# A change to a kernel

A Trainium2 kernel in raw Bass. Each change is traced through the code before it is run; then its result is given, and at the end why.

## The inputs

From the reference program:

~~~python
kernel_name = 'mk_seq_postln_d1_jaxref_r8_38e36b'
~~~

The reference program's inputs, by name, type and shape:

~~~text
L0_attn_x: float32 [32, 256, 128]
L0_attn_in_proj_w: float32 [512, 128]
L0_attn_in_proj_b: float32 [512]
L0_attn_conv_w: float32 [256, 1, 4]
L0_attn_conv_b: float32 [256]
L0_attn_A_log: float32 [256, 16]
L0_attn_B_param: float32 [256, 16]
L0_attn_C_param: float32 [256, 16]
L0_attn_log_dt: float32 [256]
L0_attn_out_proj_w: float32 [128, 256]
L0_attn_out_proj_b: float32 [128]
L0_ffn_shared_w1: float32 [256, 128]
L0_ffn_shared_w2: float32 [128, 256]
L0_ffn_expert_w1: float32 [8, 256, 128]
L0_ffn_expert_w2: float32 [8, 128, 256]
L0_ffn_router_w: float32 [8, 128]
L0_ffn_ln_gamma: float32 [128]
L0_ffn_ln_beta: float32 [128]
~~~

## The kernel

This version passes the check below. Parts that the changes do not touch are left out, as marked.

~~~python
from contextlib import ExitStack
import concourse.bass as bass
from concourse import mybir
F32 = mybir.dt.float32
I32 = mybir.dt.int32
ALU = mybir.AluOpType
ACT = mybir.ActivationFunctionType
AX = mybir.AxisListType
P = 128
BATCH, SEQ, DM = 32, 256, 128
TOK = BATCH * SEQ
DI = 256
NH = DI // P
NST = 16
L = 32
CH = SEQ // L
NC = BATCH * CH
NI = 32
TAPS = 4
BLK = 512
NBLK = TOK // BLK
BB = BLK // SEQ
CB = BLK // L
TB = BLK // P
NT = TOK // P
NE = 8
FF = 256
FH = FF // P
ROW = DM + 1
HALVES = 2
HB = NBLK // HALVES
HT = NT // HALVES
ST = HT + NE
SLOT_TILES = HALVES * ST
PADW = SEQ + TAPS - 1
EPS = 1e-5
RING = 16
LOAD = 4
YR = 8
FILL = ST // 2
def build(nc, xT, x, in_wT, in_w_nat, in_b, conv_w, conv_b, a_log, b_par, c_par, log_dt, out_wT, out_b,
          sw1, sw2, ew1, ew2, routerT, gamma, beta, out):
    sorted_rows = nc.dram_tensor("sorted_rows", (SLOT_TILES * P, ROW), F32).ap()
    routed_out = nc.dram_tensor("routed_out", (TOK + SLOT_TILES * P, DM), F32).ap()
# ... lines 45 to 48 left out
    with ExitStack() as ctx:
        def sb(name, shape, dt=F32):
            return ctx.enter_context(nc.sbuf_tensor(name, shape, dt))
        def sem(name):
            return ctx.enter_context(nc.semaphore(name))
        bank = [ctx.enter_context(nc.psum_tensor(f"bank{n}", [P, 512], F32)) for n in range(8)]
# ... lines 55 to 64 left out
        hT = o_reg[:, :].rearrange("p (k n) -> p k n", n=BLK)
        xn = e_reg[:, :].rearrange("p (t d) -> p t d", d=DM)
        def halved(b):
            return b[:, 0:NC].rearrange("p (a c) -> p a c", a=HALVES)
# ... lines 69 to 83 left out
        w_rt = sb("w_rt", [P, NE])
# ... lines 85 to 104 left out
        half_neg = sb("half_neg", [P, 2 * TB])
        logits = sb("logits", [P, NE, NT])
        w_tap3 = logits[:, 0:4, :].rearrange("p e t -> p (e t)")
        top_p = sb("top_p", [P, NT])
        slot = sb("slot", [P, NT], I32)
        tile_expert = sb("tile_expert", [P, SLOT_TILES], I32)
        sc = u_reg
        dt_ = sc[:, 0:2]
# ... lines 113 to 131 left out
        GW = (1 + NE) * FF
# ... lines 133 to 143 left out
        route_scratch = [o_reg[:, (NBLK - 4) * BLK:], work[:, 0:2048]]
        rt = [[scr[:, 256 * n:256 * (n + 1)].rearrange("p (e t) -> p e t", e=NE) for n in range(4)] for scr in route_scratch]
        lead_mask = late[:, 1536:1792].rearrange("p (e t) -> p e t", e=NE)
        tri = late[:, 1792:1920]
        ones = late[:, 1920:2048]
        w8 = work[:, 7168:7176]
        one8 = work[:, 7176:7184]
        h1 = [[u_reg[:, v0 + 128 + 512 * (2 * r + h):v0 + 640 + 512 * (2 * r + h)] for h in range(FH)] for r in range(2)]
        zt = [z_rows[:, m, :] for m in range(RING)]
        ids = sb("ids", [P, RING], I32)
        hb = [work[:, 128 * r:128 * r + 128] for r in range(4)]
        w1s = [work[:, 512 + 256 * r:768 + 256 * r] for r in range(4)]
        ab = [work[:, 1536 + 256 * r:1792 + 256 * r] for r in range(4)]
        yt = [work[:, 2560 + 128 * r:2688 + 128 * r] for r in range(YR)]
        yb = [work[:, 3584 + 512 * r:4096 + 512 * r].rearrange("p (j d) -> p j d", j=TB) for r in range(4)]
        ob = [work[:, 5632 + 512 * r:6144 + 512 * r].rearrange("p (j d) -> p j d", j=TB) for r in range(3)]
        fill = work[:, 2048:2048 + FILL * ROW].rearrange("p (j w) -> p j w", w=ROW)
        S = {n: sem(n) for n in (
            "params_in", "consts", "tb_act", "tb_dve", "w3_s", "w3_t", "w3_c", "a_tmp", "a_add", "tb_zero", "tb_zero_dve", "tb_place_act", "tb_place_dve", "tb_place_pool",
            "xT_in0", "xT_in1", "a_x1", "a_mm", "a_evac", "a_conv", "a_silu", "a_tr",
            "b_s", "b_y", "b_h", "b_d0", "b_evac",
            "x_in0s", "x_in1s", "x_in2s", "outb_in", "c_u", "cT_in0", "cT_in1", "c_x2", "c_gate", "c_ytr", "c_mul_p", "c_mul_v", "c_xb", "c_out", "c_r",
            "c_st", "c_ag", "c_rs", "c_xn", "c_z", "c_zt", "c_hT", "c_l", "c_lg",
            "r_dve", "r_exp", "r_pe", "r_cst", "fill_in", "unused", "scat0", "scat1",
            "w_in", "w_q", "w_t", "w_c", "s_up", "s_act", "s_dn", "s_add",
            "d_in0", "d_in1", "d_in2", "d_in3", "d_t", "d_h", "d_w", "d_id", "d_up", "d_act", "d_o", "d_y",
            *(f"d_sc{m}" for m in range(8)), "e_in0", "e_in1", "e_in2", "e_in3", "e_y", "e_st", "e_ag", "e_rs", "e_n",
            "e_out0", "e_out1", "e_out2")}
        NPAR = 13
        block = ctx.enter_context(nc.Block())
        @block.sync
        def _(sp):
            for dst, src in ((w_in[:, :], in_wT), (in_b_sb, in_b), (conv_w_sb, conv_w), (conv_b_sb, conv_b),
                             (logdt, log_dt), (alog, a_log), (bpar, b_par), (cpar, c_par),
                             (w_out[:, :, :], out_wT), (w_rt[:, :], routerT), (gam, gamma), (bet, beta), (w_nat, in_w_nat)):
                sp.dma_start(dst, src).then_inc(S["params_in"], 16)
            for k in range(NBLK):
                if k >= 2:
                    sp.wait_ge(S["a_mm"], k - 1)
                sp.dma_start(xT_sb[k % 2], xT[:, k * BLK:(k + 1) * BLK]).then_inc(S[f"xT_in{k % 2}"], 16)
            for k in range(NBLK):
                if k < 2:
                    sp.wait_ge(S["a_mm"], NBLK - 1 + k)
                else:
                    sp.wait_ge(S["c_x2"], k - 1)
                sp.dma_start(xT_sb[k % 2], xT[:, k * BLK:(k + 1) * BLK]).then_inc(S[f"cT_in{k % 2}"], 16)
                if k == 0:
                    sp.wait_ge(S["tb_place_pool"], 8)
                if k >= 3:
                    sp.wait_ge(S["c_r"], k - 2)
                sp.dma_start(x_in[k % 3], x_tiles[k]).then_inc(S[f"x_in{k % 3}s"], 16)
            sp.wait_ge(S["c_ytr"], NH * NBLK)
            n1 = nat1.rearrange("p (e h d) -> p e h d", h=FH, d=DM)
            n2 = nat2.rearrange("p (e f) -> p e f", f=FF)
            sp.dma_start(n1[:, 0, :, :], sw1.rearrange("(h p) d -> p h d", p=P)).then_inc(S["w_in"], 16)
            for e in range(NE):
                sp.dma_start(n1[:, 1 + e, :, :], ew1[e].rearrange("(h p) d -> p h d", p=P)).then_inc(S["w_in"], 16)
            sp.dma_start(n2[:, 0, :], sw2).then_inc(S["w_in"], 16)
            sp.dma_start(n2[:, 1:, :], ew2.rearrange("e d f -> d e f")).then_inc(S["w_in"], 16)
            def take(k):
                if k % HB == 0:
                    for m in range(YR):
                        sp.wait_ge(S[f"d_sc{m}"], 16 * (ST // YR) * (k // HB + 1))
                if k >= 4:
                    sp.wait_ge(S["e_n"], TB * (k - 3))
                sp.dma_start(yb[k % 4], routed_tiles[k]).then_inc(S[f"e_in{k % 4}"], 16)
            def give(k):
                sp.wait_ge(S["e_n"], TB * (k + 1))
                sp.dma_start(out_tiles[k], ob[k % 3]).then_inc(S[f"e_out{k % 3}"], 16)
            for g in range(SLOT_TILES // LOAD):
                if g * LOAD % ST == 0:
                    sp.wait_ge(S[f"scat{g * LOAD // ST}"], 16 * HT)
                if g >= RING // LOAD:
                    sp.wait_ge(S["d_t"], (g - RING // LOAD + 1) * LOAD)
                    sp.wait_ge(S["d_id"], g - RING // LOAD + 1)
                at = (g * LOAD) % RING
                half, tile = divmod(g * LOAD, ST)
                sp.dma_start(z_rows[:, at:at + LOAD, :], sorted_slots[half, :, tile:tile + LOAD, :])\
                    .then_inc(S[f"d_in{g % 4}"], 16)
                if g == E_GROUP:
                    for k in range(4):
                        take(k)
                if g >= E_GROUP + 2:
                    give(g - E_GROUP - 2)
                    take(g - E_GROUP + 2)
            for k in range(SLOT_TILES // LOAD - E_GROUP - 2, NBLK):
                give(k)
                if k + 4 < NBLK:
                    take(k + 4)
            for r in range(3):
                sp.wait_ge(S[f"e_out{r}"], 16 * ((NBLK + 2 - r) // 3))
        @block.tensor
        def _(pe):
# ... lines 237 to 240 left out
            for h in range(NH):
                last = nc.tensor.transpose(bank[7][:, h * P:(h + 1) * P], w_nat[:, h, :], ident[:, :])
            last.then_inc(S["w3_t"], 1)
            for k in range(NBLK):
                pe.wait_ge(S[f"xT_in{k % 2}"], 16 * (k // 2 + 1))
# ... lines 246 to 248 left out
                for h in range(NH):
                    mm(bank[2 * (k % 2) + h][:, :], w_in[:, h * P:(h + 1) * P], xT_sb[k % 2],
                       start=True, stop=True).then_inc(S["a_x1"], 1)
                if k == 0:
                    pe.wait_ge(S["w3_c"], 1)
                for h in range(NH):
                    last = mm(bank[4 + 2 * (k % 2) + h][:, :], w_tap3[:, h * P:(h + 1) * P], xT_sb[k % 2],
                              start=True, stop=True)
                last.then_inc(S["a_mm"], 1)
            pe.wait_ge(S["tb_place_act"], 8)
            pe.wait_ge(S["tb_place_dve"], 8)
# ... lines 260 to 262 left out
            def chunk_states(i, r, peel):
                if not peel:
                    pe.wait_ge(S["b_h"], i - 1)
                for h in range(NH):
                    last = mm(halved(bank[4 + r]), enter[:, h, bass.ds(i, 1), :].rearrange("p a m -> p (a m)"),
                              u_all[:, :, h, i, :],
                              start=(h == 0), stop=(h == NH - 1))
                last.then_inc(S["b_s"], 1)
            def outputs(i, r, peel, then):
                if not peel:
                    pe.wait_ge(S["b_evac"], (i - 1) * 2)
                for h in range(NH):
                    mm(halved(bank[2 * r + h]), toep[:, h, bass.ds(i, 1), :].rearrange("p a m -> p (a m)"),
                       u_all[:, :, h, i, :], start=True, stop=False)
                then()
                pe.wait_ge(S["b_h"], i + 1)
                hv = states[r].rearrange("p (b c) -> p b c", c=CH)
                for h in range(NH):
                    ov = bank[2 * r + h][:, 0:NC].rearrange("p (b c) -> p b c", c=CH)
                    last = mm(ov[:, :, 1:CH], leave[:, h, bass.ds(i, 1), :].rearrange("p a m -> p (a m)"),
                              hv[:, :, 0:CH - 1], start=False, stop=True)
                last.then_inc(S["b_y"], 1)
            chunk_states(0, 0, True)
            outputs(0, 0, True, lambda: chunk_states(1, 1, True))
            outputs(1, 1, True, lambda: chunk_states(2, 0, False))
            for j in range(1, NI // 2 - 1):
                outputs(j * 2, 0, False, lambda: chunk_states(j * 2 + 1, 1, False))
# ... lines 290 to 292 left out
            def x2(k):
                pe.wait_ge(S[f"cT_in{k % 2}"], 16 * (k // 2 + 1))
                if k:
                    pe.wait_ge(S["c_gate"], NH * k)
                else:
                    pe.wait_ge(S["b_evac"], 2 * NI)
                for h in range(NH):
                    last = mm(bank[h][:, :], w_in[:, DI + h * P:DI + (h + 1) * P], xT_sb[k % 2], start=True, stop=True)
                last.then_inc(S["c_x2"], 1)
            def project(k):
                pe.wait_ge(S["c_mul_p"], k + 1)
                pe.wait_ge(S["c_mul_v"], k + 1)
                if k >= 2:
                    pe.wait_ge(S["c_r"], k - 1)
                for j in range(TB):
                    for h in range(NH):
                        last = mm(bank[2 + k % 2][:, j * P:(j + 1) * P], yT[k % 3][h].rearrange("p (m j) -> p j m", j=TB)[:, j, :],
                                  w_out[:, h, :], start=(h == 0), stop=(h == NH - 1))
                last.then_inc(S["c_out"], 1)
            def turn_z(k):
                pe.wait_ge(S["c_z"], TB * (k + 1))
                if k >= 2:
                    pe.wait_ge(S["c_hT"], k - 1)
                for j in range(TB):
                    last = nc.tensor.transpose(bank[4 + k % 2][:, j * P:(j + 1) * P], z_rows[:, TB * k + j, 0:DM],
                                               ident[:, :])
                last.then_inc(S["c_zt"], 1)
            def route(k):
                pe.wait_ge(S["c_hT"], k + 1)
                if k:
                    pe.wait_ge(S["c_lg"], k)
                for j in range(TB):
                    last = mm(bank[6][:, NE * j:NE * (j + 1)], hT[:, k, j * P:(j + 1) * P], w_rt[:, :],
                              start=True, stop=True)
                last.then_inc(S["c_l"], 1)
            def count(a):
                pe.wait_ge(S["r_dve"], a * R_LAST + R_HOT)
                mm(bank[7][:, 0:256], tri, rt[a][0].rearrange("p e t -> p (e t)"), start=True, stop=True)
                mm(bank[7][:, 256:512], ones, rt[a][0].rearrange("p e t -> p (e t)"), start=True,
                   stop=True).then_inc(S["r_pe"], 1)
            x2(0)
            x2(1)
            for k in range(NBLK + 4):
                if k < NBLK:
                    project(k)
                if k == R_AT + 1:
                    count(0)
                if k + 2 < NBLK:
                    x2(k + 2)
                if 3 <= k < NBLK + 3:
                    turn_z(k - 3)
                if k >= 4:
                    route(k - 4)
            count(1)
            tv = tern[:, :]
            for g in range(9):
                pe.wait_ge(S["w_q"], 14)
                if g >= 2:
                    pe.wait_ge(S["w_c"], g - 1)
                for m in range(4):
                    n = 4 * g + m
                    last = nc.tensor.transpose(bank[2 + g % 2][:, m * P:(m + 1) * P], tv[:, n * P:(n + 1) * P], ident[:, :])
                last.then_inc(S["w_t"], 1)
            pe.wait_ge(S["w_c"], 9)
            def up(k):
                if k >= 2:
                    pe.wait_ge(S["s_act"], FH * (k - 1))
                for h in range(FH):
                    last = mm(bank[2 * (k % 2) + h][:, :], w1T[:, h * P:(h + 1) * P], hT[:, k, :], start=True, stop=True)
                last.then_inc(S["s_up"], 1)
            def down(k):
                pe.wait_ge(S["s_act"], FH * (k + 1))
                if k >= 2:
                    pe.wait_ge(S["s_add"], k - 1)
                for j in range(TB):
                    for h in range(FH):
                        last = mm(bank[4 + k % 2][:, j * P:(j + 1) * P], h1[k % 2][h][:, j * P:(j + 1) * P],
                                  w2T[:, h * P:(h + 1) * P], start=(h == 0), stop=(h == FH - 1))
                last.then_inc(S["s_dn"], 1)
            up(0)
            for k in range(NBLK):
# ... lines 374 to 377 left out
            pe.wait_ge(S["s_add"], NBLK)
            pe.wait_ge(S["r_dve"], HALVES * R_LAST)
            def turn(j):
                pe.wait_ge(S[f"d_in{j // LOAD % 4}"], 16 * (j // RING + 1))
                if j >= 2:
                    pe.wait_ge(S["d_h"], j - 1)
                nc.tensor.transpose(bank[j % 2][:, 0:P], zt[j % RING][:, 0:DM], ident[:, :]).then_inc(S["d_t"], 1)
            def expert_up(j):
                pe.wait_ge(S["d_h"], j + 1)
                pe.wait_ge(S["d_w"], j + 1)
                if j >= 2:
                    pe.wait_ge(S["d_act"], j - 1)
                for h in range(FH):
                    last = mm(bank[2 + j % 2][:, h * P:(h + 1) * P], w1s[j % 4][:, h * P:(h + 1) * P], hb[j % 4],
                              start=True, stop=True)
                last.then_inc(S["d_up"], 1)
            def expert_down(j):
                e = pe.value_load(tile_expert[0:1, j:j + 1], min_val=0, max_val=NE - 1)
                pe.wait_ge(S["d_act"], j + 1)
                if j >= 2:
                    pe.wait_ge(S["d_y"], j - 1)
                for h in range(FH):
                    last = mm(bank[4 + j % 2][:, 0:DM], ab[j % 4][:, h * P:(h + 1) * P],
                              w2T[:, bass.ds(e * FF + (FF + h * P), DM)], start=(h == 0), stop=(h == FH - 1))
                last.then_inc(S["d_o"], 1)
            for j in range(SLOT_TILES + 4):
                if j < SLOT_TILES:
# ... lines 405 to 410 left out
        def _(act):
# ... lines 412 to 417 left out
            def evac(k):
                if k >= 2:
                    act.wait_ge(S["a_conv"], 4 * (k - 1))
                    act.wait_ge(S["a_tmp"], NH * (k - 1))
                for h in range(NH):
                    act.wait_ge(S["a_x1"], NH * k + h + 1)
                    af(x1p[k % 2][h][:, :, TAPS - 1:], bank[2 * (k % 2) + h][:, :].rearrange("p (b t) -> p b t", b=BB),
                       ACT.Identity, bias=in_b_sb[:, h:h + 1]).then_inc(S["a_evac"], 1)
            def first_tap(k):
                act.wait_ge(S["a_evac"], NH * (k + 1))
                if k:
                    act.wait_ge(S["a_add"], NH * k)
                for h in range(NH):
                    af(tmp[h].rearrange("p (b t) -> p b t", b=BB), x1p[k % 2][h][:, :, 0:SEQ], ACT.Copy,
                       scale=conv_w_sb[:, h, 0:1]).then_inc(S["a_tmp"], 1)
# ... lines 433 to 453 left out
            def b_evac(i, r):
                act.wait_ge(S["b_y"], i + 1)
                for h in range(NH):
                    af(u_all[:, :, h, bass.ds(i, 1), :].rearrange("p a x c -> p a (x c)"), halved(bank[2 * r + h]),
                       ACT.Copy).then_inc(S["b_evac"], 1)
# ... lines 459 to 461 left out
            def gates(k):
                act.wait_ge(S["c_x2"], k + 1)
                if k >= 2:
                    act.wait_ge(S["c_mul_p"], k - 1)
                    act.wait_ge(S["c_mul_v"], k - 1)
                elif k == 0:
                    act.wait_ge(S["b_y"], NI)
                    act.wait_ge(S["fill_in"], 16 * (SLOT_TILES // FILL))
                for h in range(NH):
                    af(gate[k % 2][h], bank[h][:, :], ACT.Silu, bias=in_b_sb[:, 2 + h:3 + h]).then_inc(S["c_gate"], 1)
            def norm_T(k):
                act.wait_ge(S["c_zt"], k + 1)
                if k == NBLK - 4:
                    act.wait_ge(S["r_dve"], R_LAST)
                af(hT[:, k, :], bank[4 + k % 2][:, :], ACT.Identity, bias=bet, scale=gam).then_inc(S["c_hT"], 1)
            def ffn_norm(k):
                act.wait_ge(S["c_xn"], TB * (k + 1))
                if k == 0:
                    act.wait_ge(S["r_cst"], 8)
                for j in range(TB):
                    af(z_rows[:, TB * k + j, 0:DM], xn[:, TB * k + j, :], ACT.Copy,
                       scale=rsd[k % 2][:, 1, j:j + 1]).then_inc(S["c_z"], 1)
            gates(0)
            gates(1)
# ... lines 486 to 492 left out
            for g in range(9):
                act.wait_ge(S["w_t"], g + 1)
                both = u_reg[:, 2 * GW:4 * GW]
                af(both[:, 512 * g:512 * (g + 1)], bank[2 + g % 2][:, :], ACT.Copy).then_inc(S["w_c"], 1)
            act.wait_ge(S["r_dve"], HALVES * R_LAST)
            af(logits[:, :, :], logits[:, :, :], ACT.Exp).then_inc(S["r_exp"], 1)
            for k in range(NBLK):
                act.wait_ge(S["s_up"], k + 1)
# ... lines 501 to 504 left out
            def d_norm(j):
                act.wait_ge(S["d_t"], j + 1)
                if j >= 4:
                    act.wait_ge(S["d_up"], j - 3)
                af(hb[j % 4], bank[j % 2][:, 0:P], ACT.Identity, bias=bet, scale=gam).then_inc(S["d_h"], 1)
            def d_silu(j):
                act.wait_ge(S["d_up"], j + 1)
                if j >= 4:
                    act.wait_ge(S["d_o"], j - 3)
                af(ab[j % 4], bank[2 + j % 2][:, 0:FF], ACT.Silu).then_inc(S["d_act"], 1)
            def e_norm(k):
                act.wait_ge(S["e_rs"], k + 1)
                if k >= 3:
                    act.wait_ge(S[f"e_out{k % 3}"], 16 * (k // 3))
                for j in range(TB):
                    af(ob[k % 3][:, j, :], yb[k % 4][:, j, :], ACT.Identity, bias=rs[k % 2][:, 3, j:j + 1],
                       scale=rs[k % 2][:, 1, j:j + 1]).then_inc(S["e_n"], 1)
            for j in range(SLOT_TILES + 2):
                if j < SLOT_TILES:
                    d_norm(j)
                if j >= 2:
                    d_silu(j - 2)
                if j >= E_AT + 2 and (j - E_AT - 2) % 4 == 0 and (j - E_AT - 2) // 4 < HB - 1:
                    e_norm((j - E_AT - 2) // 4)
            for k in range(HB - 1, NBLK):
                e_norm(k)
        @block.vector
        def _(dve):
            v = nc.vector
            n_tb = [0]
            def table(ins):
                ins.then_inc(S["tb_dve"], 1)
                n_tb[0] += 1
            def settled():
                dve.wait_ge(S["tb_dve"], n_tb[0])
            v.memset(toep, 0.0).then_inc(S["tb_zero_dve"], 1)
            v.memset(enter, 0.0).then_inc(S["tb_zero_dve"], 1)
            dve.wait_ge(S["params_in"], 16 * NPAR)
            for h in range(NH):
                v.tensor_scalar(w_nat[:, h, :], w_nat[:, h, :], conv_w_sb[:, h, TAPS - 1:TAPS], None,
                                ALU.mult).then_inc(S["w3_s"], 1)
            table(v.tensor_tensor(tap_bias, in_b_sb[:, 0:NH], conv_w_sb[:, :, TAPS - 1], ALU.mult))
            dve.wait_ge(S["tb_act"], 2)
            dtb = dt_.rearrange("p (h a) -> p h a", a=1).broadcast_to([P, NH, NST])
            table(v.tensor_tensor(a_, aexp, dtb, ALU.mult))
            table(v.tensor_tensor(db, bpar, dtb, ALU.mult))
# ... lines 551 to 553 left out
            def wide(ap):
                return ap.rearrange("p h n -> p (h n)").rearrange("p (m a) -> p m a", a=1).broadcast_to([P, NH * NST, L])
            def times(ap):
                return ap.rearrange("p (a t) -> p a t", a=1).broadcast_to([P, NH * NST, L])
            def flat(ap):
                return ap.rearrange("p h n t -> p (h n) t")
            table(v.tensor_tensor(flat(pw_r), wide(a_), times(t_rev), ALU.mult))
            table(v.tensor_tensor(flat(pw_f), wide(a_), times(t_fwd), ALU.mult))
            dve.wait_ge(S["tb_act"], 3)
            table(v.tensor_tensor(tap_bias, tap_bias, conv_b_sb, ALU.add))
            table(v.tensor_tensor(flat(esrc), flat(pw_r), wide(db), ALU.mult))
            table(v.tensor_tensor(flat(ksrc), flat(pw_r), wide(wk), ALU.mult))
# ... lines 566 to 571 left out
            for h in range(NH):
                table(v.tensor_reduce(kpad[:, h, 0:L], ksrc[:, h, :, :].rearrange("p n t -> p t n"), AX.X, ALU.add))
                table(v.transpose(etr[:, h, :, :].rearrange("p n i -> p (n i)"), esrc[:, h, :, :].rearrange("p n t -> p (n t)")))
                table(v.transpose(otr[:, h, :, :].rearrange("p t i -> p (t i)"), osrc[:, h, :, :].rearrange("p t s -> p (t s)")))
# ... lines 576 to 587 left out
            def conv(k):
# ... lines 589 to 591 left out
                for n, tap in enumerate((2, 1)):
                    for h in range(NH):
# ... lines 594 to 599 left out
                        v.scalar_tensor_tensor(out=av, in0=x1p[k % 2][h][:, :, tap:tap + SEQ],
                                               scalar=conv_w_sb[:, h, tap:tap + 1], in1=prev, op0=ALU.mult,
                                               op1=ALU.add).then_inc(S["a_conv"], 1)
            def spread(k):
                dve.wait_ge(S["a_silu"], NH * (k + 1))
                if k == 0:
                    dve.wait_ge(S["tb_place_dve"], 8)
                    dve.wait_ge(S["tb_place_act"], 8)
                for h in range(NH):
                    v.transpose(u_all[:, k // HB, h, :, CB * (k % HB):CB * (k % HB + 1)].rearrange("p i c -> p c i"),
                                acc[k % 3][h].rearrange("p (c t) -> p c t", t=L)).then_inc(S["a_tr"], 1)
            conv(0)
# ... lines 612 to 615 left out
            def scan(i, r, peel):
                dve.wait_ge(S["b_s"], i + 1)
                dve.wait_ge(S["b_d0"], i + 1)
                if not peel:
                    dve.wait_ge(S["b_y"], i - 1)
                v.tensor_tensor_scan(states[r], decay_row[r], bank[4 + r][:, 0:NC], 0.0, ALU.mult,
                                     ALU.add).then_inc(S["b_h"], 1)
            scan(0, 0, True)
            scan(1, 1, True)
            with dve.Fori(1, NI // 2) as j:
                scan(j * 2, 0, False)
                scan(j * 2 + 1, 1, False)
            def gather(k, h):
                v.transpose(yT[k % 3][h].rearrange("p (c t) -> p c t", t=L),
                            u_all[:, k // HB, h, :, CB * (k % HB):CB * (k % HB + 1)].rearrange("p i c -> p c i"))\
                    .then_inc(S["c_ytr"], 1)
            def gate_mul(k):
                dve.wait_ge(S["c_gate"], NH * (k + 1))
                dve.wait_ge(S["c_ytr"], NH * (k + 1))
                v.tensor_tensor(yT[k % 3][1], yT[k % 3][1], gate[k % 2][1], ALU.mult).then_inc(S["c_mul_v"], 1)
            def residual(k):
                dve.wait_ge(S["c_out"], k + 1)
                dve.wait_ge(S["c_xb"], k + 1)
                if k >= 2:
                    dve.wait_ge(S["c_xn"], TB * (k - 1))
                v.tensor_tensor(res[k % 2], bank[2 + k % 2][:, :].rearrange("p (j d) -> p j d", j=TB),
                                x_in[k % 3], ALU.add).then_inc(S["c_r"], 1)
            def bn_sums(k):
                dve.wait_ge(S["c_r"], k + 1)
                for j in range(TB):
                    v.bn_stats(stats[k % 2][:, j, :], res[k % 2][:, j, :]).then_inc(S["c_st"], 1)
            def bn_join(k):
                if k >= 2:
                    dve.wait_ge(S["c_rs"], k - 1)
                for j in range(TB):
                    dve.wait_ge(S["c_st"], TB * k + j + 1)
                    v.bn_aggr(mv[k % 2][:, j, :], stats[k % 2][:, j, :]).then_inc(S["c_ag"], 1)
            def variances(k, between):
                t, var = rs[k % 2], mv[k % 2][:, :, 1]
                dve.wait_ge(S["c_ag"], TB * (k + 1))
                v.tensor_scalar(t[:, 0, :], var, EPS, None, ALU.add).then_inc(S["c_u"], 1)
                between(0)
                dve.wait_ge(S["c_u"], 4 * k + 1)
                v.reciprocal(t[:, 2, :], t[:, 0, :]).then_inc(S["c_u"], 1)
                between(1)
                dve.wait_ge(S["c_u"], 4 * k + 2)
                v.tensor_tensor(t[:, 3, :], t[:, 2, :], var, ALU.mult).then_inc(S["c_u"], 1)
                dve.wait_ge(S["c_u"], 4 * k + 3)
                v.tensor_scalar(t[:, 1, :], t[:, 3, :], EPS, None, ALU.add).then_inc(S["c_u"], 1)
            def normalise(k):
                dve.wait_ge(S["c_rs"], k + 1)
                for j in range(TB):
                    v.tensor_scalar(xn[:, TB * k + j, :], res[k % 2][:, j, :], mv[k % 2][:, j, 0:1],
                                    rsd[k % 2][:, 0, j:j + 1], ALU.subtract, ALU.mult).then_inc(S["c_xn"], 1)
            def keep_logits(k):
                dve.wait_ge(S["c_l"], k + 1)
                v.tensor_copy(logits[:, :, TB * k:TB * (k + 1)].rearrange("p e j -> p j e"),
                              bank[6][:, 0:TB * NE].rearrange("p (j e) -> p j e", e=NE)).then_inc(S["c_lg"], 1)
            n_r = [0]
            def r_step(ins):
                ins.then_inc(S["r_dve"], 1)
                n_r[0] += 1
                dve.wait_ge(S["r_dve"], n_r[0])
            def over_t(ap):
                return ap.rearrange("p (e a) -> p e a", a=1).broadcast_to([P, NE, HT])
            def over_e(ap):
                return ap.rearrange("p (a t) -> p a t", a=1).broadcast_to([P, NE, HT])
            def by_t(ap):
                return ap.rearrange("p e t -> p t e")
            def part(a, at, width):
                return route_scratch[a][:, 1024 + at:1024 + at + width]
            def pick(a):
                mx, best = part(a, 0, HT), part(a, HT, HT)
                hot, wide8 = rt[a][0], rt[a][1]
                lg = logits[:, :, HT * a:HT * (a + 1)]
                dve.wait_ge(S["c_lg"], HB * (a + 1))
                dve.wait_ge(S["r_cst"], 8)
                r_step(v.tensor_reduce(mx, by_t(lg), AX.X, ALU.max))
                r_step(v.tensor_tensor(hot, lg, over_e(mx), ALU.is_equal))
                r_step(v.tensor_tensor(hot, hot, over_t(w8), ALU.mult))
                r_step(v.tensor_reduce(best, by_t(hot), AX.X, ALU.max))
                r_step(v.tensor_copy(wide8, over_t(w8)))
                r_step(v.tensor_tensor(hot, wide8, over_e(best), ALU.is_equal))
                assert n_r[0] == a * R_LAST + R_HOT
            def place(a):
                hot, tot, run, rank = rt[a]
                mx, posf, hif = part(a, 0, HT), part(a, 2 * HT, HT), part(a, 3 * HT, HT)
                cnt, cnt_i = part(a, 128, NE), part(a, 136, NE).bitcast(I32)
                tiles, upto, base = part(a, 144, NE), part(a, 152, NE), part(a, 160, NE)
                slot_lo, slot_hi = part(a, 168, HT).bitcast(I32), part(a, 200, HT).bitcast(I32)
                ef = part(a, 240, ST)
                sl = slot[:, HT * a:HT * (a + 1)]
                dve.wait_ge(S["r_pe"], a + 1)
                r_step(v.tensor_copy(tot, bank[7][:, 256:512].rearrange("p (e t) -> p e t", e=NE)))
                r_step(v.tensor_tensor_scan(run.rearrange("p e t -> p (e t)"), lead_mask.rearrange("p e t -> p (e t)"),
                                            tot.rearrange("p e t -> p (e t)"), 0.0, ALU.mult, ALU.add))
                r_step(v.tensor_tensor(rank, run, tot, ALU.subtract))
                r_step(v.tensor_tensor(rank, bank[7][:, 0:256].rearrange("p (e t) -> p e t", e=NE), rank, ALU.add))
                r_step(v.tensor_scalar(cnt, run[:, :, HT - 1], float(P - 1), None, ALU.add))
                r_step(v.tensor_copy(cnt_i, cnt))
                r_step(v.tensor_scalar(cnt_i, cnt_i, 7, None, ALU.arith_shift_right))
                r_step(v.tensor_copy(tiles, cnt_i))
                r_step(v.tensor_tensor_scan(upto, one8, tiles, 0.0, ALU.mult, ALU.add))
                r_step(v.tensor_tensor(base, upto, tiles, ALU.subtract))
                r_step(v.tensor_scalar(base, base, float(P), None, ALU.mult))
                r_step(v.tensor_tensor(rank, rank, over_t(base), ALU.add))
                r_step(v.tensor_tensor(rank, rank, hot, ALU.mult))
                r_step(v.tensor_reduce(posf, by_t(rank), AX.X, ALU.add))
                r_step(v.tensor_copy(sl, posf))
                r_step(v.tensor_scalar(slot_lo, sl, P - 1, None, ALU.bitwise_and))
                r_step(v.tensor_scalar(slot_hi, sl, 7, None, ALU.arith_shift_right))
                r_step(v.tensor_copy(posf, slot_lo))
                r_step(v.tensor_copy(hif, slot_hi))
                r_step(v.tensor_scalar(hif, hif, float(a * P * ST), None, ALU.add))
                r_step(v.scalar_tensor_tensor(out=sl, in0=posf, scalar=float(ST), in1=hif, op0=ALU.mult, op1=ALU.add))
                assert n_r[0] == a * R_LAST + R_SLOT
                ej = route_scratch[a][:, 256:256 + ST * NE].rearrange("p (j e) -> p j e", e=NE)
                r_step(v.tensor_tensor(ej, tile_no[:, :].rearrange("p (j a) -> p j a", a=1).broadcast_to([P, ST, NE]),
                                       upto.rearrange("p (a e) -> p a e", a=1).broadcast_to([P, ST, NE]), ALU.is_ge))
                r_step(v.tensor_reduce(ef, ej, AX.X, ALU.add))
                r_step(v.tensor_scalar(ef, ef, float(NE - 1), None, ALU.min))
                r_step(v.tensor_copy(tile_expert[:, ST * a:ST * (a + 1)], ef))
                lg = logits[:, :, HT * a:HT * (a + 1)]
                r_step(v.tensor_tensor(lg, lg, over_e(mx), ALU.subtract))
                assert n_r[0] == (a + 1) * R_LAST, n_r[0]
            dve.wait_ge(S["b_evac"], 2 * NI)
            dve.wait_ge(S["fill_in"], 16 * (SLOT_TILES // FILL))
            for k in range(3):
                for h in range(NH):
                    gather(k, h)
            gate_mul(0)
            for k in range(NBLK + 5):
                if k < NBLK:
                    residual(k)
                if k + 1 < NBLK:
                    gate_mul(k + 1)
                if k < NBLK:
                    bn_sums(k)
                if 1 <= k <= NBLK:
                    normalise(k - 1)
                if k < NBLK:
                    bn_join(k)
                if k >= 5:
                    keep_logits(k - 5)
                if k < NBLK:
                    variances(k, lambda h: gather(k + 3, h) if k + 3 < NBLK else None)
                if k == R_AT:
                    pick(0)
                if k == R_AT + 1:
                    place(0)
            dve.wait_ge(S["c_out"], NBLK)
            pick(1)
            place(1)
            n_w = [0]
            def w_step(ins):
                ins.then_inc(S["w_q"], 1)
                n_w[0] += 1
                dve.wait_ge(S["w_q"], n_w[0])
            dve.wait_ge(S["w_in"], 16 * (NE + 3))
            w_step(v.tensor_reduce(scale1, nat1.rearrange("p (r d) -> p r d", d=DM), AX.X, ALU.add, apply_absolute_value=True))
            w_step(v.tensor_reduce(scale2, nat2.rearrange("p (r f) -> p r f", f=FF), AX.X, ALU.add, apply_absolute_value=True))
            w_step(v.tensor_scalar(scale1, scale1, 1.0 / DM, EPS, ALU.mult, ALU.max))
            w_step(v.tensor_scalar(scale2, scale2, 1.0 / FF, EPS, ALU.mult, ALU.max))
            w_step(v.tensor_scalar(hs12, s12, 0.5, None, ALU.mult))
            w_step(v.tensor_scalar(nhs12, s12, -0.5, None, ALU.mult))
            for nat, lo, n, wd, to in ((nat1, 0, 18, DM, 0), (nat2, 18, 9, FF, GW)):
                def per_row(ap):
                    return ap[:, lo:lo + n].rearrange("p (r a) -> p r a", a=1).broadcast_to([P, n, wd])
# ... lines 784 to 789 left out
            dve.wait_ge(S["r_exp"], 1)
            w_step(v.tensor_reduce(top_p[:, :], by_t(logits[:, :, :]), AX.X, ALU.add))
            w_step(v.reciprocal(top_p[:, :], top_p[:, :]))
            for k in range(NBLK):
                dve.wait_ge(S["s_dn"], k + 1)
                xv = xn[:, TB * k:TB * (k + 1), :]
                v.tensor_tensor(xv, bank[4 + k % 2][:, :].rearrange("p (j d) -> p j d", j=TB), xv,
                                ALU.add).then_inc(S["s_add"], 1)
            def fetch(j):
                e = dve.value_load(tile_expert[0:1, j:j + 1], min_val=0, max_val=NE - 1)
                if j >= 4:
                    dve.wait_ge(S["d_up"], j - 3)
# ... lines 802 to 811 left out
            def d_rows(j):
                dve.wait_ge(S["d_o"], j + 1)
                if j >= YR:
                    dve.wait_ge(S[f"d_sc{j % YR}"], 16 * (j // YR))
                v.tensor_copy(yt[j % YR], bank[4 + j % 2][:, 0:DM]).then_inc(S["d_y"], 1)
            def e_sum(k):
                dve.wait_ge(S[f"e_in{k % 4}"], 16 * (k // 4 + 1))
                for j in range(TB):
                    v.scalar_tensor_tensor(out=yb[k % 4][:, j, :], in0=yb[k % 4][:, j, :],
                                           scalar=top_p[:, TB * k + j:TB * k + j + 1], in1=xn[:, TB * k + j, :],
                                           op0=ALU.mult, op1=ALU.add).then_inc(S["e_y"], 1)
                if k >= 2:
                    dve.wait_ge(S["e_rs"], k - 1)
# ... lines 825 to 840 left out
        def _(pool):
# ... lines 842 to 844 left out
            g.iota(t_rev, pattern=[[-1, L]], base=L - 1, channel_multiplier=0,
                   allow_small_or_imprecise_dtypes=True).then_inc(S["consts"], 1)
            g.iota(t_fwd, pattern=[[1, L]], base=1, channel_multiplier=0,
                   allow_small_or_imprecise_dtypes=True).then_inc(S["consts"], 1)
            g.memset(ident[:, :], 0.0).then_inc(S["consts"], 1)
            g.memset(first_mask[:, :, :], 1.0).then_inc(S["consts"], 1)
# ... lines 851 to 859 left out
            def place(n):
                h, q = divmod(n, 4)
                rows = slice(32 * q, 32 * q + 32)
                g.tensor_copy(leave[rows, h, :, 32 * q:32 * q + 32],
                              otr[rows, h, :, :].rearrange("p t i -> p i t")).then_inc(S["tb_place_pool"], 1)
                pool.wait_ge(S["tb_place_pool"], n + 1)
            for k in range(NBLK):
                for h in range(NH):
                    pool.wait_ge(S["a_tmp"], NH * k + h + 1)
                    pool.wait_ge(S["a_conv"], 4 * k + 2 + h + 1)
                    g.tensor_tensor(acc[k % 3][h], acc[k % 3][h], tmp[h], ALU.add).then_inc(S["a_add"], 1)
                if k % 2:
                    pool.wait_ge(S["a_add"], NH * (k + 1))
                    place(k // 2)
            def multipliers(i, r, peel):
                if not peel:
                    pool.wait_ge(S["b_h"], i - 1)
                g.tensor_tensor(decay_row[r], first_mask[:, :, :].rearrange("p b c -> p (b c)"),
                                decay[:, bass.ds(i, 1)].broadcast_to([P, NC]), ALU.mult).then_inc(S["b_d0"], 1)
# ... lines 879 to 886 left out
            g.iota(w8, pattern=[[-1, NE]], base=NE, channel_multiplier=0,
                   allow_small_or_imprecise_dtypes=True).then_inc(S["r_cst"], 1)
            g.iota(tile_no[:, :], pattern=[[1, ST]], base=0, channel_multiplier=0,
                   allow_small_or_imprecise_dtypes=True).then_inc(S["r_cst"], 1)
            pool.wait_ge(S["r_cst"], 5)
            g.memset(lead_mask[:, :, 0:1], 0.0).then_inc(S["r_cst"], 1)
# ... lines 893 to 907 left out
            with pool.Fori(13, NI // 2) as j:
                multipliers(j * 2, 0, False)
                multipliers(j * 2 + 1, 1, False)
            pool.wait_ge(S["fill_in"], 16 * (SLOT_TILES // FILL))
            def multiply(k):
                pool.wait_ge(S["c_gate"], NH * (k + 1))
                pool.wait_ge(S["c_ytr"], NH * (k + 1))
                g.tensor_tensor(yT[k % 3][0], yT[k % 3][0], gate[k % 2][0], ALU.mult).then_inc(S["c_mul_p"], 1)
                pool.wait_ge(S[f"x_in{k % 3}s"], 16 * (k // 3 + 1))
                g.tensor_tensor(x_in[k % 3], x_in[k % 3],
                                outb[:, :].rearrange("p (a d) -> p a d", a=1).broadcast_to([P, TB, DM]),
                                ALU.add).then_inc(S["c_xb"], 1)
            n_p = [0]
            pool_chain = sem("pool_chain")
            def chain(ins):
                ins.then_inc(pool_chain, 1)
                n_p[0] += 1
                pool.wait_ge(pool_chain, n_p[0])
            def rstd(k):
                pool.wait_ge(S["c_u"], 4 * (k + 1))
                if k >= 2:
                    pool.wait_ge(S["c_z"], TB * (k - 1))
                g.tensor_tensor(rsd[k % 2][:, 0:2, :].rearrange("p a j -> p (a j)"), rs[k % 2][:, 0:2, :].rearrange("p a j -> p (a j)"),
                                half_neg[:, :], ALU.pow).then_inc(S["c_rs"], 1)
            pool.wait_ge(S["outb_in"], 16)
            multiply(0)
            multiply(1)
            g.iota(z_rows[:, :, DM:ROW].bitcast(I32).rearrange("p t a -> p (t a)"), pattern=[[BLK, NBLK], [1, TB]], base=0,
                   channel_multiplier=TB).then_inc(S["r_cst"], 1)
            def sort_rows(a, first, last):
                if first == 0:
                    pool.wait_ge(S["r_dve"], a * R_LAST + R_SLOT)
                for t in range(HT * a + first, HT * a + last):
                    g.indirect_dma_start(sorted_rows, bass.IndirectOffsetOnAxis(ap=slot[:, t:t + 1], axis=0),
                                         z_rows[:, t, :], None).then_inc(S[f"scat{a}"], 16)
# ... lines 943 to 952 left out
            def scatter(j):
                pool.wait_ge(S["d_y"], j + 1)
                pool.wait_ge(S["d_id"], j // LOAD + 1)
                g.indirect_dma_start(routed_out, bass.IndirectOffsetOnAxis(ap=ids[:, j % RING:j % RING + 1], axis=0),
                                     yt[j % YR], None).then_inc(S[f"d_sc{j % YR}"], 16)
            def e_rstd(k):
                pool.wait_ge(S["e_ag"], TB * (k + 1))
                if k >= 2:
                    pool.wait_ge(S["e_n"], TB * (k - 1))
                t = rs[k % 2]
                chain(g.tensor_scalar(t[:, 0, :], mv[k % 2][:, :, 1], EPS, None, ALU.add))
                g.tensor_scalar(t[:, 2, :], mv[k % 2][:, :, 0], -1.0, None, ALU.mult).then_inc(pool_chain, 1)
                n_p[0] += 1
                chain(g.tensor_tensor(t[:, 1, :], t[:, 0, :], half_neg[:, 0:TB], ALU.pow))
                g.tensor_tensor(t[:, 3, :], t[:, 2, :], t[:, 1, :], ALU.mult).then_inc(S["e_rs"], 1)
            for j in range(SLOT_TILES):
                scatter(j)
                if j >= E_AT and (j - E_AT) % 4 == 0 and (j - E_AT) // 4 < HB - 1:
                    e_rstd((j - E_AT) // 4)
            for k in range(HB - 1, NBLK):
                e_rstd(k)
TB_TR = 21
R_HOT, R_SLOT, R_LAST = 6, 27, 32
R_AT = 12
SORTS = 4
E_AT = 48
E_GROUP = 15
def kernel(**inputs):
    import numpy as np
    import concourse.bacc as bacc
    from concourse.bass_utils import run_bass_kernel_spmd as run
    a = {k: np.asarray(v) for k, v in inputs.items()}
    rows = np.ascontiguousarray(a["L0_attn_x"].reshape(TOK, DM))
    def halves(w):
        return np.ascontiguousarray(np.moveaxis(w.reshape((-1, P) + w.shape[1:]), 0, 1))
    arrays = {
        "xT": np.ascontiguousarray(rows.T), "x": rows,
        "in_wT": np.ascontiguousarray(a["L0_attn_in_proj_w"].T), "in_w_nat": halves(a["L0_attn_in_proj_w"][:DI]), "in_b": halves(a["L0_attn_in_proj_b"]),
        "conv_w": halves(a["L0_attn_conv_w"].reshape(DI, TAPS)), "conv_b": halves(a["L0_attn_conv_b"]),
        "a_log": halves(a["L0_attn_A_log"]), "b_par": halves(a["L0_attn_B_param"]),
        "c_par": halves(a["L0_attn_C_param"]), "log_dt": halves(a["L0_attn_log_dt"]),
        "out_wT": halves(a["L0_attn_out_proj_w"].T), "out_b": a["L0_attn_out_proj_b"],
        "sw1": a["L0_ffn_shared_w1"], "sw2": a["L0_ffn_shared_w2"], "ew1": a["L0_ffn_expert_w1"],
        "ew2": a["L0_ffn_expert_w2"], "routerT": np.ascontiguousarray(a["L0_ffn_router_w"].T),
        "gamma": a["L0_ffn_ln_gamma"].reshape(DM, 1), "beta": a["L0_ffn_ln_beta"].reshape(DM, 1),
    }
    nc = bacc.Bacc("TRN2", target_bir_lowering=False, num_devices=1)
    args = [nc.dram_tensor(n, v.shape, F32, kind="ExternalInput").ap() for n, v in arrays.items()]
    out = nc.dram_tensor("out", (TOK, DM), F32, kind="ExternalOutput").ap()
    build(nc, *args, out)
    r = run(nc, [arrays], core_ids=[0])
    return r.results[0]["out"].reshape(BATCH, SEQ, DM)
~~~

## The check

Each version is built for the chip and then run in the instruction-level simulator with its race detector on. The run must end, and the outputs must be finite and agree with the reference within bounds. A version can fail by a data race, a semaphore race, a deadlock, NaN or inf, wrong values, a read of memory that it has not written, or a refusal by the build. The simulator fills memory that was never written with NaN and refuses most reads of bytes that still belong to an earlier tile.

## Change 1, to the kernel above

~~~diff
--- before.py
+++ after.py
@@ -163,7 +163,7 @@
             "xT_in0", "xT_in1", "a_x1", "a_mm", "a_evac", "a_conv", "a_silu", "a_tr",
             "b_s", "b_y", "b_h", "b_d0", "b_evac",
             "x_in0s", "x_in1s", "x_in2s", "outb_in", "c_u", "cT_in0", "cT_in1", "c_x2", "c_gate", "c_ytr", "c_mul_p", "c_mul_v", "c_xb", "c_out", "c_r",
-            "c_st", "c_ag", "c_rs", "c_xn", "c_z", "c_zt", "c_hT", "c_l", "c_lg",
+            "c_st", "c_ag", "c_rs", "c_xn", "c_z", "c_zt", "c_hT", "c_l",
             "r_dve", "r_exp", "r_pe", "r_cst", "fill_in", "unused", "scat0", "scat1",
             "w_in", "w_q", "w_t", "w_c", "s_up", "s_act", "s_dn", "s_add",
             "d_in0", "d_in1", "d_in2", "d_in3", "d_t", "d_h", "d_w", "d_id", "d_up", "d_act", "d_o", "d_y",
@@ -319,10 +319,8 @@
                 last.then_inc(S["c_zt"], 1)
             def route(k):
                 pe.wait_ge(S["c_hT"], k + 1)
-                if k:
-                    pe.wait_ge(S["c_lg"], k)
-                for j in range(TB):
-                    last = mm(bank[6][:, NE * j:NE * (j + 1)], hT[:, k, j * P:(j + 1) * P], w_rt[:, :],
+                for j in range(TB):
+                    last = mm(bank[6][:, NE * (TB * k + j):NE * (TB * k + j + 1)], hT[:, k, j * P:(j + 1) * P], w_rt[:, :],
                               start=True, stop=True)
                 last.then_inc(S["c_l"], 1)
             def count(a):
@@ -667,10 +665,6 @@
                 for j in range(TB):
                     v.tensor_scalar(xn[:, TB * k + j, :], res[k % 2][:, j, :], mv[k % 2][:, j, 0:1],
                                     rsd[k % 2][:, 0, j:j + 1], ALU.subtract, ALU.mult).then_inc(S["c_xn"], 1)
-            def keep_logits(k):
-                dve.wait_ge(S["c_l"], k + 1)
-                v.tensor_copy(logits[:, :, TB * k:TB * (k + 1)].rearrange("p e j -> p j e"),
-                              bank[6][:, 0:TB * NE].rearrange("p (j e) -> p j e", e=NE)).then_inc(S["c_lg"], 1)
             n_r = [0]
             def r_step(ins):
                 ins.then_inc(S["r_dve"], 1)
@@ -688,8 +682,10 @@
                 mx, best = part(a, 0, HT), part(a, HT, HT)
                 hot, wide8 = rt[a][0], rt[a][1]
                 lg = logits[:, :, HT * a:HT * (a + 1)]
-                dve.wait_ge(S["c_lg"], HB * (a + 1))
+                dve.wait_ge(S["c_l"], HB * (a + 1))
                 dve.wait_ge(S["r_cst"], 8)
+                r_step(v.tensor_copy(lg.rearrange("p e t -> p t e"), bank[6][:, 256 * a:256 * (a + 1)]
+                                     .rearrange("p (t e) -> p t e", e=NE)))
                 r_step(v.tensor_reduce(mx, by_t(lg), AX.X, ALU.max))
                 r_step(v.tensor_tensor(hot, lg, over_e(mx), ALU.is_equal))
                 r_step(v.tensor_tensor(hot, hot, over_t(w8), ALU.mult))
@@ -744,7 +740,7 @@
                 for h in range(NH):
                     gather(k, h)
             gate_mul(0)
-            for k in range(NBLK + 5):
+            for k in range(NBLK + 1):
                 if k < NBLK:
                     residual(k)
                 if k + 1 < NBLK:
@@ -755,8 +751,6 @@
                     normalise(k - 1)
                 if k < NBLK:
                     bn_join(k)
-                if k >= 5:
-                    keep_logits(k - 5)
                 if k < NBLK:
                     variances(k, lambda h: gather(k + 3, h) if k + 3 < NBLK else None)
                 if k == R_AT:
@@ -972,7 +966,7 @@
             for k in range(HB - 1, NBLK):
                 e_rstd(k)
 TB_TR = 21
-R_HOT, R_SLOT, R_LAST = 6, 27, 32
+R_HOT, R_SLOT, R_LAST = 7, 28, 33
 R_AT = 12
 SORTS = 4
 E_AT = 48
~~~

### Trace

1. The hunks in order.
 - `c_lg` leaves the semaphore names.
 - `route(k)` on TensorE loses `wait_ge(S["c_lg"], k)`. Its output moves from columns 0:32 of bank 6 to columns 32k:32k+32.
 - `keep_logits`, the VectorE copy from bank 6 to `logits` for each block, is removed with its `c_l` wait and its `c_lg` increment.
 - `pick(a)` waits for `c_l` >= 8(a+1) and copies `bank[6][:, 256a:256a+256]` into `logits[:, :, 64a:64a+64]` as one more `r_step`.
 - The VectorE loop shrinks from 21 trips to 17, and the `keep_logits` call goes.
 - `R_HOT, R_SLOT, R_LAST` become 7, 28, 33.

2. Name and counts. No printed line of the new version uses `c_lg`; the omitted lines stay unseen. `pick` now has 7 steps before its assert, which equals R_HOT. `place` has 21 steps up to the slot assert, giving 28, and then `ej`, `ef`, the min, `tile_expert` and the `lg` subtraction, giving 33. For a = 1 the asserts read 33+7, 33+28 and 66. All three asserts hold, and users such as `count`, `sort_rows` and `norm_T` go through the names.

3. Shapes and layout. NT = 64, HT = 32, NBLK = 16, HB = 8, TB = 4 and NE = 8. Step 1 gave the logits slice as 64a:64a+64; that is corrected here, since `lg` is `logits[:, :, 32a:32a+32]`. Block k, tile j writes column 8(4k+j). The last start is 8·63 = 504 and ends at 512 fp32, exactly one 2 KiB bank. Half a holds tiles 32a to 32a+31, so its columns are 256a to 256a+255. The view "p (t e) -> p t e" matches `lg.rearrange("p e t -> p t e")`, [128, 32, 8] on both sides. VectorE may read fp32 PSUM and write SBUF.

4. Do the many `start=True` matmuls in bank 6 damage earlier logits? Each is a complete one-matmul result. By the Trainium skill's page on PSUM, the first-matmul flag clears written bits over the bank and leaves the data alone. No later accumulation uses the earlier columns, so blocks 0 to 7 keep their values.

5. Shortened loop. The last needed bodies are `residual(15)` at k = 15 and `normalise(15)` at k = 16, and range(17) contains 16. Trips 17 to 20 held only `keep_logits(12..15)`. Their waits on `c_l` are replaced by `dve.wait_ge(S["c_l"], 16)` in `pick(1)`, ahead of its first write to `route_scratch[1]` = `work[:, 0:2048]`. That closes the question of reusing `work` too early.

6. Can `pick(0)` be reached without deadlock? It stands at k = 12 and needs `c_l` = 8, from `route(7)` in TensorE trip 11. That trip runs `project(11)` (gate_mul(11), VectorE k = 10), `x2(13)`, `turn_z(8)` (`c_z` 36, from normalise(8), VectorE k = 9) and `route(7)` (`c_hT` 8). Nothing there needs `pick(0)`. The old `keep_logits(7)` sat in the same VectorE trip with the same `c_l` wait. ScalarE's order in the loop is left out, but its printed dependence on the routing is `norm_T(12)`, which waits for `r_dve` 33. No cycle appears.

7. Bank 6 at first trips. `route(0)` writes 0:32, `route(1)` writes 32:64, each gated only by `c_hT`. No engine reads bank 6 on a printed line until `pick(0)`, so dropping the `c_lg` wait leaves only TensorE touching it. All these writes complete before the reader, because `c_l` >= 8 follows `route(7)` and matmuls complete in order.

8. What happens beside the read in `pick(0)`? The new copy reads `bank[6][:, 0:256]` on all 128 partitions. TensorE trip 12 runs `project(12)`, `x2(14)`, `turn_z(9)`, `route(8)`, and the last writes `bank[6][:, 256:288]` on all partitions. The bytes are disjoint, but bank and quadrants are the same. Is `route(8)` made to follow the copy? Its own wait is `c_hT` >= 9, from `norm_T(8)`, which needs `c_zt` 9 out of trip 11. `project(12)` needs `c_mul_v` 13 (gate_mul(12), VectorE k = 11) and `c_r` 11. `x2(14)` needs `c_gate` 28, from `gates(13)`, which waits for `c_mul` 12. `turn_z(9)` needs `c_z` 40, from normalise(9) at VectorE k = 10. None waits for any step of `pick(0)`. The first such TensorE wait is `count(0)` in trip 13, `r_dve` >= 7, which comes after `route(8)`.

9. Is the copy made to follow `route(8)` instead? `c_l` >= 8 is met by `route(7)`; `route(8)` makes it 9. In VectorE trip 12, `residual(12)` waits for `c_out` 13, signalled by `project(12)`, which is issued before `route(8)` and says nothing of its completion. `gate_mul(13)` needs `gates(13)`, hence `x2(13)` of trip 11. `normalise(11)` needs `c_rs` 12, whose `rstd(11)` waits for `c_z` 40, hence normalise(9). `bn_join(12)` needs only `c_rs` 11. The hidden ScalarE order cannot help: any TensorE signal after `route(8)` comes from trip 13, where the next `c_out` is `project(13)`; no printed wait before the copy asks for it. `turn_z(10)` and later signals sit behind `count(0)`, which needs the copy itself.

10. So `route(8)` and the copy have no order either way. The Trainium skill's page on PSUM states that a TensorE write and a VectorE read of one bank and quadrant collide even at disjoint columns, and asks for guarding by bank. Formerly `route(8)` waited for `c_lg` 8 and `keep_logits(8)` for `c_l` 9, so the two alternated. A schedule may still finish `route(8)` during the rest of VectorE trip 12, so the overlap in time is possible rather than certain; the missing order is certain.

11. The second half. `pick(1)` waits for `c_l` 16, after `route(15)`, the last writer of bank 6 in this phase. `count(1)` then writes bank 7 after `r_dve` 40. Later `w_t` transposes use banks 2 and 3. This read is clean.

12. `logits` writes: `w_tap3` shares the buffer, but its last use is the TensorE pass signalled by `a_mm`, long before `pick(0)`. `place(0)` alters only tiles 0:32 and `pick(1)` writes 32:64. The exponential waits for `r_dve` 66. These are ordered.

13. Weighing: counts, shapes, values and progress all hold. The one fault is the unordered pair in bank 6, `route(8)` writing 256:288 against the first `r_step` of `pick(0)` reading 0:256. The forecast is a race report on that bank; the doubt left is whether the detector judges by bank or by bytes.

Verdict before the run: it fails with a data race (chance of passing: 23 in 100).

### Result

The version failed with a data race.

~~~text
PsumBankConflict: PSUM bank conflict (core 0): DVE READ(bank6) and the earlier PE WRITE(bank6) both use PSUM bank 6, partitions 0-31, and nothing orders them: the earlier instruction is PE instruction #468 and engine DVE is only synchronized with PE instructions through #458.
Prior Instruction I-1010 :  PE Matmult out=[dt.float32@bank6_set+280:[[512, 128], [1, 8]]] in=[dt.float32@w_rt_set:[[8, 128], [1, 8]], dt.float32@o_reg_set+4480:[[8192, 128], [1, 128]]] start_tensor_calc=True stop_tensor_calc=True tile_size=(128, 128) tile_position=(0, 0)  update:S[c_l]++1
Current Instruction I-6054 : DVE TensorCopy wait:S[r_cst]>=8 out=[dt.float32@logits_set:[[512, 128], [1, 32], [64, 8]]] in=[dt.float32@bank6_set:[[512, 128], [1, 256]]]  update:S[r_dve]++1
~~~

## Trying a fix

Steps 8 to 10 found this fault. PE instruction #468 is `route(8)`'s first matmul; DVE is synchronized through #458, inside `route(7)`. The DVE TensorCopy is `pick(0)`'s first step. `route(8)` must wait for that copy: delaying the copy meets `route(9)`, and bank 7 takes `count(0)`.

~~~diff
--- before.py
+++ after.py
@@ -320,4 +320,6 @@
             def route(k):
                 pe.wait_ge(S["c_hT"], k + 1)
+                if k == HB:
+                    pe.wait_ge(S["r_dve"], 1)
                 for j in range(TB):
                     last = mm(bank[6][:, NE * (TB * k + j):NE * (TB * k + j + 1)], hT[:, k, j * P:(j + 1) * P], w_rt[:, :],
~~~

The first `r_dve` increment belongs to the copy, so routes 8 to 15 follow it in queue order; `pick(1)` still waits for all sixteen. The new risk is a deadlock. VectorE trip 12 needs `project(12)`, which TensorE issues before `route(8)`, and the old `c_lg` wait held `route(8)` in nearly the same place. Later `r_dve` increments follow the counted one. The remaining doubt is the unseen ScalarE order or a second hidden bank conflict. Chance of passing: 92 in 100.

The patched version passed the check.

The run confirms that the wait on the first `r_dve` increment closes the reported pair without a deadlock; the patched version was not run on a chip. The patch cures the fault, giving up overlap of the copy with `route(8)` and TensorE work behind it. The try's "`route(8)`'s first matmul" is false: `bank6_set+280` and the `c_l` update mark the last. "#458, inside `route(7)`" is false too: ten instructions back is `project(12)`'s end. "`route(8)` must wait for that copy: delaying the copy meets `route(9)`" is also false: `route(9)` is issued after `count(0)`, whose wait for `r_dve` >= 7 already puts it behind the copy. A wait for `c_l` >= 9 before the copy in `pick(0)` alone would therefore order the pair the other way; this was not run. Swapping banks 6 and 7 between `route(8)` onward and `count` might also serve.

## Why change 1 failed

The rule that decides the case is the message's own: one PSUM bank, shared partitions and no order between the engines is a conflict, whatever the columns. The passing kernel alternated the two engines with `c_lg` and `c_l`. By the Trainium skill's PSUM page, such an overlap on a chip raises `PSUM_COLLISION` and corrupts reads, so harm is possible when the two meet in time; not run.

The trace in hindsight. The forecast of the trace was right. Steps 8 and 9 decided it, naming `route(8)` against the first `r_step` of `pick(0)` and `project(12)` as the last ordered PE work. One false statement stands in step 1: "into `logits[:, :, 64a:64a+64]`"; HT is 32, so the slice is 32a:32a+32, as step 3 corrects. The doubt in step 13, "whether the detector judges by bank or by bytes", is settled: by bank, since columns 280:288 and 0:256 do not overlap. Steps 6 and 9 met ScalarE's left-out loop order; the synchronization limit in the message agrees with step 9's conclusion, and the patched version ran to the end.

To carry over. When a per-block PSUM handshake is replaced by one batched read, check whether the producer's next block can write the same bank and quadrants during that read, even at other columns. A wait on the count of the last needed block does not hold back the block after it.
